# Attention start-up reordered on three engines: first-half scores, modulation columns, gate-B broadcast, second-half projections and weight decoding

A Trainium2 kernel in raw Bass, reviewed for correctness before it was run.

## The reference

~~~python
import numpy as np
import jax
import jax.numpy as jnp
def _softmax(x, axis=-1):
    return jax.nn.softmax(x, axis=axis)
def _gelu(x):
    return jax.nn.gelu(x, approximate=True)
def _silu(x):
    return jax.nn.silu(x)
def _sigmoid(x):
    return jax.nn.sigmoid(x)
def _layernorm(x, axis=-1, eps=1e-05):
    m = jnp.mean(x, axis=axis, keepdims=True)
    v = jnp.var(x, axis=axis, keepdims=True)
    return (x - m) / jnp.sqrt(v + eps)
def _scatter_add(tgt, idx, src, axis=0):
    return tgt.at[idx].add(src)
def _segment_sum(src, seg, n):
    return jax.ops.segment_sum(src, seg, n)
kernel_name = 'mk_adaln_d1_jaxref_r8_cd9d0f'
def setup_inputs(seed: int=0):
    np.random.seed(seed)
    _w = jnp.asarray
    def _L0_attn_setup():
        import jax, jax.numpy as jnp
        import numpy as np
        B, T, D_MODEL = (4, 512, 256)
        D_LATENT = 64
        D_COMP = 32
        THETA = 10000.0
        LN_EPS = 1e-05
        def _rope_tables(seq_len: int, dim: int):
            inv_freq = 1.0 / THETA ** (jnp.arange(0, dim, 2, dtype=jnp.float32) / dim)
            freqs = jnp.arange(seq_len, dtype=jnp.float32)[:, None] * inv_freq[None, :]
            cos = jnp.concatenate([jnp.cos(freqs), jnp.cos(freqs)], axis=-1)
            sin = jnp.concatenate([jnp.sin(freqs), jnp.sin(freqs)], axis=-1)
            return (cos, sin)
        def _rotate_half(x):
            x1, x2 = jnp.split(x, 2, axis=-1)
            return jnp.concatenate([-x2, x1], axis=-1)
        key = jax.random.key(seed)
        ks = jax.random.split(key, 8)
        s = 0.02
        return {'x': jax.random.normal(ks[0], (B, T, D_MODEL), dtype=jnp.float32), 'W_to_kv': jax.random.normal(ks[1], (D_LATENT, D_MODEL), dtype=jnp.float32) * s, 'W_compress': jax.random.normal(ks[2], (D_COMP, D_LATENT), dtype=jnp.float32) * s, 'ln_gamma': jnp.ones((D_COMP,), dtype=jnp.float32), 'ln_beta': jnp.zeros((D_COMP,), dtype=jnp.float32), 'W_q_comp': jax.random.normal(ks[3], (D_COMP, D_COMP), dtype=jnp.float32) * s, 'W_kv_comp': jax.random.normal(ks[4], (2 * D_COMP, D_COMP), dtype=jnp.float32) * s, 'W_comp2lat': jax.random.normal(ks[5], (D_LATENT, D_COMP), dtype=jnp.float32) * s, 'W_out_res': jnp.zeros((D_MODEL, D_LATENT), dtype=jnp.float32), 'b_out_res': jnp.zeros((D_MODEL,), dtype=jnp.float32)}
    _L0_attn_in = _L0_attn_setup()
    def _L0_ffn_setup():
        import jax, jax.numpy as jnp
        import numpy as np
        BLOCK_SIZE = 32
        HIDDEN_SIZE = 256
        MLP_DIM = 2048
        NVFP4_LUT = jnp.array([0.0, 0.5, 1.0, 1.5, 2.0, 3.0, 4.0, 6.0, 0.0, -0.5, -1.0, -1.5, -2.0, -3.0, -4.0, -6.0], dtype=jnp.float32)
        def dequant_nvfp4(W_packed, scales, block=BLOCK_SIZE):
            N = W_packed.shape[0]
            low = W_packed & 15
            high = W_packed >> 4 & 15
            idx = jnp.stack([low, high], axis=-1).reshape(N, -1)
            vals = NVFP4_LUT[idx]
            K = vals.shape[1]
            vals = vals.reshape(N, K // block, block) * scales[:, :, None]
            return vals.reshape(N, K)
        key = jax.random.key(seed)
        ks = jax.random.split(key, 7)
        x = jax.random.normal(ks[0], (4, 32, HIDDEN_SIZE), dtype=jnp.float32)
        gate_W_packed = jax.random.randint(ks[1], (MLP_DIM, HIDDEN_SIZE // 2), 0, 32, dtype=jnp.int32)
        gate_scales = jax.random.uniform(ks[2], (MLP_DIM, HIDDEN_SIZE // BLOCK_SIZE), dtype=jnp.float32) * 0.1 + 0.001
        up_W_packed = jax.random.randint(ks[3], (MLP_DIM, HIDDEN_SIZE // 2), 0, 32, dtype=jnp.int32)
        up_scales = jax.random.uniform(ks[4], (MLP_DIM, HIDDEN_SIZE // BLOCK_SIZE), dtype=jnp.float32) * 0.1 + 0.001
        down_W_packed = jax.random.randint(ks[5], (HIDDEN_SIZE, MLP_DIM // 2), 0, 32, dtype=jnp.int32)
        down_scales = jax.random.uniform(ks[6], (HIDDEN_SIZE, MLP_DIM // BLOCK_SIZE), dtype=jnp.float32) * 0.1 + 0.001
        return {'x': x, 'gate_W_packed': gate_W_packed, 'gate_scales': gate_scales, 'up_W_packed': up_W_packed, 'up_scales': up_scales, 'down_W_packed': down_W_packed, 'down_scales': down_scales}
    _L0_ffn_in = _L0_ffn_setup()
    _L0_c = _w((lambda *s: np.random.randn(*s).astype(np.float32) * 0.05)(1, 256))
    _L0_wmod = _w((lambda *s: np.random.randn(*s).astype(np.float32) * 0.05)(256, 6 * 256) * 256 ** (-0.5))
    _d = {'L0_attn_x': _L0_attn_in['x'], 'L0_attn_W_to_kv': _L0_attn_in['W_to_kv'], 'L0_attn_W_compress': _L0_attn_in['W_compress'], 'L0_attn_ln_gamma': _L0_attn_in['ln_gamma'], 'L0_attn_ln_beta': _L0_attn_in['ln_beta'], 'L0_attn_W_q_comp': _L0_attn_in['W_q_comp'], 'L0_attn_W_kv_comp': _L0_attn_in['W_kv_comp'], 'L0_attn_W_comp2lat': _L0_attn_in['W_comp2lat'], 'L0_attn_W_out_res': _L0_attn_in['W_out_res'], 'L0_attn_b_out_res': _L0_attn_in['b_out_res'], 'L0_ffn_gate_W_packed': _L0_ffn_in['gate_W_packed'], 'L0_ffn_gate_scales': _L0_ffn_in['gate_scales'], 'L0_ffn_up_W_packed': _L0_ffn_in['up_W_packed'], 'L0_ffn_up_scales': _L0_ffn_in['up_scales'], 'L0_ffn_down_W_packed': _L0_ffn_in['down_W_packed'], 'L0_ffn_down_scales': _L0_ffn_in['down_scales'], 'L0_c': _L0_c, 'L0_wmod': _L0_wmod}
    _x0 = _d['L0_attn_x']
    _d['L0_attn_x'] = jax.random.normal(jax.random.fold_in(jax.random.key(seed), 1), (1, 1024, 256), dtype=_x0.dtype)
    del _x0
    return _d
def reference(L0_attn_x, L0_attn_W_to_kv, L0_attn_W_compress, L0_attn_ln_gamma, L0_attn_ln_beta, L0_attn_W_q_comp, L0_attn_W_kv_comp, L0_attn_W_comp2lat, L0_attn_W_out_res, L0_attn_b_out_res, L0_ffn_gate_W_packed, L0_ffn_gate_scales, L0_ffn_up_W_packed, L0_ffn_up_scales, L0_ffn_down_W_packed, L0_ffn_down_scales, L0_c, L0_wmod):
    def _L0_attn_ref(x, W_to_kv, W_compress, ln_gamma, ln_beta, W_q_comp, W_kv_comp, W_comp2lat, W_out_res, b_out_res):
        import jax, jax.numpy as jnp
        import numpy as np
        B, T, D_MODEL = (4, 512, 256)
        D_LATENT = 64
        D_COMP = 32
        THETA = 10000.0
        LN_EPS = 1e-05
        def _rope_tables(seq_len: int, dim: int):
            inv_freq = 1.0 / THETA ** (jnp.arange(0, dim, 2, dtype=jnp.float32) / dim)
            freqs = jnp.arange(seq_len, dtype=jnp.float32)[:, None] * inv_freq[None, :]
            cos = jnp.concatenate([jnp.cos(freqs), jnp.cos(freqs)], axis=-1)
            sin = jnp.concatenate([jnp.sin(freqs), jnp.sin(freqs)], axis=-1)
            return (cos, sin)
        def _rotate_half(x):
            x1, x2 = jnp.split(x, 2, axis=-1)
            return jnp.concatenate([-x2, x1], axis=-1)
        Bx, Tx, _ = x.shape
        dc = W_compress.shape[0]
        kv_latent = x @ W_to_kv.T
        c = kv_latent @ W_compress.T
        mu = jnp.mean(c, axis=-1, keepdims=True)
        var = jnp.mean((c - mu) ** 2, axis=-1, keepdims=True)
        ch = (c - mu) * jax.lax.rsqrt(var + LN_EPS) * ln_gamma + ln_beta
        q = ch @ W_q_comp.T
        kv = ch @ W_kv_comp.T
        k, v = jnp.split(kv, 2, axis=-1)
        cos, sin = _rope_tables(Tx, dc)
        q = q * cos + _rotate_half(q) * sin
        k = k * cos + _rotate_half(k) * sin
        scale = 1.0 / jnp.sqrt(jnp.float32(dc))
        scores = jnp.einsum('btd,bsd->bts', q, k) * scale
        causal = jnp.tril(jnp.ones((Tx, Tx), dtype=bool))
        scores = jnp.where(causal[None], scores, jnp.float32(-1e+30))
        attn = jax.nn.softmax(scores, axis=-1)
        o = jnp.einsum('bts,bsd->btd', attn, v)
        z = o @ W_comp2lat.T
        out = z @ W_to_kv + z @ W_out_res.T + b_out_res
        return out
    def _L0_ffn_ref(x, gate_W_packed, gate_scales, up_W_packed, up_scales, down_W_packed, down_scales):
        import jax, jax.numpy as jnp
        import numpy as np
        BLOCK_SIZE = 32
        HIDDEN_SIZE = 256
        MLP_DIM = 2048
        NVFP4_LUT = jnp.array([0.0, 0.5, 1.0, 1.5, 2.0, 3.0, 4.0, 6.0, 0.0, -0.5, -1.0, -1.5, -2.0, -3.0, -4.0, -6.0], dtype=jnp.float32)
        def dequant_nvfp4(W_packed, scales, block=BLOCK_SIZE):
            N = W_packed.shape[0]
            low = W_packed & 15
            high = W_packed >> 4 & 15
            idx = jnp.stack([low, high], axis=-1).reshape(N, -1)
            vals = NVFP4_LUT[idx]
            K = vals.shape[1]
            vals = vals.reshape(N, K // block, block) * scales[:, :, None]
            return vals.reshape(N, K)
        B, S, H = x.shape
        xt = x.reshape(B * S, H)
        Wg = dequant_nvfp4(gate_W_packed, gate_scales)
        Wu = dequant_nvfp4(up_W_packed, up_scales)
        Wd = dequant_nvfp4(down_W_packed, down_scales)
        gate = jnp.einsum('th,nh->tn', xt, Wg)
        up = jnp.einsum('th,nh->tn', xt, Wu)
        gelu = jnp.tanh(0.7978845608028654 * (gate + 0.044715 * gate ** 3)) * gate * 0.5 + gate * 0.5
        inter = gelu * up
        out = jnp.einsum('tn,hn->th', inter, Wd)
        return out.reshape(B, S, H)
    x = L0_attn_x
    mod = (_silu(L0_c) @ L0_wmod).reshape(L0_c.shape[0], 6, 1, -1)
    sa, ca, ga, sb, cb, gb = (mod[:, 0], mod[:, 1], mod[:, 2], mod[:, 3], mod[:, 4], mod[:, 5])
    ga = (2 * (ga >= 0) - 1) * jnp.maximum(jnp.abs(ga), 0.25)
    gb = (2 * (gb >= 0) - 1) * jnp.maximum(jnp.abs(gb), 0.25)
    h = _layernorm(x, axis=-1) * (1 + ca) + sa
    x = x + ga * _L0_attn_ref(h, L0_attn_W_to_kv, L0_attn_W_compress, L0_attn_ln_gamma, L0_attn_ln_beta, L0_attn_W_q_comp, L0_attn_W_kv_comp, L0_attn_W_comp2lat, L0_attn_W_out_res, L0_attn_b_out_res)
    h = _layernorm(x, axis=-1) * (1 + cb) + sb
    x = x + gb * _L0_ffn_ref(h, L0_ffn_gate_W_packed, L0_ffn_gate_scales, L0_ffn_up_W_packed, L0_ffn_up_scales, L0_ffn_down_W_packed, L0_ffn_down_scales)
    return x
_drawn_inputs = setup_inputs
def setup_inputs(seed=0):
    import zlib
    import numpy as np
    out = dict(_drawn_inputs(seed))
    spreads = {'L0_attn_ln_gamma': (1.0, 0.6),
     'L0_attn_ln_beta': (0.0, 0.8),
     'L0_attn_W_out_res': (0.0, 0.8),
     'L0_attn_b_out_res': (0.0, 0.267)}
    factors = {'L0_attn_W_to_kv': 8.0,
     'L0_attn_W_compress': 8.0,
     'L0_attn_W_q_comp': 8.0,
     'L0_attn_W_kv_comp': 8.0,
     'L0_attn_W_comp2lat': 8.0}
    for name, (base, spread) in spreads.items():
        noise = np.random.default_rng([zlib.crc32(name.encode()), seed]).standard_normal(out[name].shape)
        drawn = base * np.exp(spread * noise) if base else spread * noise
        out[name] = jnp.asarray(drawn.astype(out[name].dtype))
    for name, factor in factors.items():
        out[name] = (out[name] * factor).astype(out[name].dtype)
    return out
~~~

## The kernel before

This version passed the check below.

Parts that the change does not touch are left out, as marked.

~~~python
from contextlib import ExitStack
import numpy as np
import concourse.bass as bass
from concourse import mybir
from concourse.alu_op_type import AluOpType as ALU
ACT = mybir.ActivationFunctionType
AX_X = mybir.AxisListType.X
F32 = mybir.dt.float32
F32R = mybir.dt.float32r
F16 = mybir.dt.float16
BF16 = mybir.dt.bfloat16
I32 = mybir.dt.int32
P = 128
T, D = 1024, 256
DLAT, DC = 64, 32
FF = 2048
TILES = T // P
HALF = 512
HT = HALF // P
KT = D // P
GROUPS = FF // (2 * P)
UNITS = 2 * GROUPS
WORDS = 3 * 2 * P
BLOCK = 32
REP = BLOCK // 2
EPS = 1e-5
SCALE = float(1.0 / np.sqrt(np.float32(DC)))
RSQRT_SEED = float(0x5F3759DF)
FP16_BIAS = 2.0 ** 14
C_ID, C_SELQ, C_SELK, C_MASK, C_MASKT, C_QM = 0, P, 2 * P, 3 * P, 4 * P, 5 * P
C_KM, C_OM, C_WM, C_N = C_QM + 1, C_QM + 2, C_QM + 3, C_QM + 4
A_KV, A_OUT, A_LAT, A_CMP, A_N = 0, D, 2 * D, 2 * D + 4 * DC, 2 * D + 5 * DC
QK = 3 * DC
OW = D + 2
B_QK, B_V, B_GAMMA, B_BETA, B_N = 0, 4 * DC, 5 * DC, 5 * DC + 1, 5 * DC + 2
SA, CA, GA, SB, CB, GB = range(6)
M_SA, M_CA, M_SB, M_CB, M_N = 0, 2, 4, 6, 8
RING = 3
N_LN1, N_LNC, N_LN2 = 0, 2, 4
DECODE_STEPS = 7
EARLY = 2
POOL_UNITS = 2 * (GROUPS - 1)
STEPS_AT_START = 11
H0_BLOCK = 5
H1_UNIT = 12
def build_block(nc, x, wmod, c_col, attn64, attn32, b_out, consts, rope, packed, scales, out):
    with ExitStack() as ctx:
        def sb(name, shape, dt=F32):
            return ctx.enter_context(nc.sbuf_tensor(name, shape, dt))
        def sem(name):
            return ctx.enter_context(nc.semaphore(name))
        ps = ctx.enter_context(nc.psum_tensor("ps", [P, 8, 512], F32))
        MODA_B, GA_B, WC_B, WO_B = 4, 5, 6, 7
        GATE, UP, Y = 0, 1, 2
        xres = sb("xres", [P, TILES, D])
        wmod_sb = sb("wmod_sb", [P, KT, 6 * D])
        c_sb = sb("c_sb", [P, KT])
        a64 = sb("a64", [DLAT, A_N])
# ... lines 59 to 66 left out
        silu_t = sb("silu_t", [P, 3, KT])
        silu = sb("silu", [P, KT])
        mods = sb("mods", [P, M_N])
        ga_t = sb("ga_t", [P, 2, D])
        ga_b = sb("ga_b", [P, D])
        gab = sb("gab", [P, D])
        gb_b = sb("gb_b", [P, D])
        wsum = sb("wsum", [DLAT, D])
        wo = sb("wo", [P, D])
        wo_hi = sb("wo_hi", [P, D], F32R)
        WOS = sb("WOS", [P, OW], F32R)
# ... lines 78 to 94 left out
        QS = sb("QS", [P, 2, HALF], F32R)
        KS = sb("KS", [P, T], F32R)
        VS = sb("VS", [P, TILES, 2, P], F32R)
# ... lines 98 to 100 left out
        PF = sb("PF", [P, RING, HALF])
        PH = sb("PH", [P, RING, HALF], F32R)
        PL = sb("PL", [P, RING, HALF], F32R)
        o_hi = sb("o_hi", [P, HALF], F32R)
        OS = sb("OS", [P, HALF], F32R)
        H = sb("H", [P, 2, 2, 2, HALF], F32R)
        dec_a = sb("dec_a", [P, WORDS], I32)
        dec_b = sb("dec_b", [P, WORDS], I32)
        WS = sb("WS", [P, 2, 2, 2, 3, 2 * P], F32R)
        wmod_flat = wmod_sb[:].rearrange("p k n -> p (k n)")
        gel = wmod_flat[:, 0:2 * HALF].rearrange("p (b n) -> p b n", b=2)
        inter = wmod_flat[:, 2 * HALF:4 * HALF].rearrange("p (b n) -> p b n", b=2)
        ys = wmod_flat[:, 4 * HALF:6 * HALF].rearrange("p (j d) -> p j d", j=HT)
        IS = sb("IS", [P, 2, 2, HALF], F32R)
# ... lines 115 to 131 left out
        modb_done = sem("modb_done")
        gb_done = sem("gb_done")
        gb_out = sem("gb_out")
        bias_done = sem("bias_done")
        sa_ready = sem("sa_ready")
        wcm_ready = sem("wcm_ready")
        wo_ready = sem("wo_ready")
        gab_ready = sem("gab_ready")
        modb_ready = sem("modb_ready")
# ... lines 141 to 149 left out
        cht_done = sem("cht_done")
        cht_ready = sem("cht_ready")
        qk_done = sem("qk_done")
        qkv_done = sem("qkv_done")
# ... lines 154 to 199 left out
        def v_views(h):
            v_ps = bank(4 * h + 1, HT * DC).rearrange("p (j d) -> p j d", j=HT).unsqueeze(2).to_broadcast([P, HT, 3, DC])
            return v_ps, [VS[:, HT * h:HT * (h + 1), a, 0:QK].rearrange("p j (r d) -> p j r d", r=3) for a in range(2)]
        def inter_low(engine, n, b, later=True):
# ... lines 204 to 213 left out
        def _(sp):
            sp.dma_start(xres[:, 0:HT, :], x_d[:, 0:HT, :]).then_inc(x_in[0], 16)
            sp.dma_start(cst[:], consts).then_inc(cst_in, 16)
            sp.dma_start(wmod_sb[:, :, 0:2 * D], wmod_d[:, :, 0:2 * D]).then_inc(wmod_in[0], 16)
            sp.dma_start(xres[:, HT:, :], x_d[:, HT:, :]).then_inc(x_in[1], 16)
            sp.dma_start(wmod_sb[:, :, 2 * D:], wmod_d[:, :, 2 * D:]).then_inc(wmod_in[1], 16)
            sp.dma_start(rope_sb[:], rope).then_inc(rope_in, 16)
            for g in range(GROUPS):
                sp.dma_start(wbuf[:, g, 0, :].bitcast(I32), packed[g]).then_inc(grp_in[g], 16)
                sp.dma_start(wbuf[:, g, 1, :],
                             scales[g].unsqueeze(1).to_broadcast([P // REP, REP, WORDS])
                             ).then_inc(grp_in[g], 16)
            for i in range(0, TILES, 2):
# ... lines 227 to 230 left out
        def _(act):
            act.dma_start(c_sb[:], c_col).then_inc(c_in, 16)
            act.dma_start(a64[:], attn64).then_inc(a64_in, 16)
            act.dma_start(a32[:], attn32).then_inc(a32_in, 16)
            act.dma_start(bout_sb[:], b_out.unsqueeze(0).to_broadcast([P, D])).then_inc(bout_in, 16)
            act.wait_ge(c_in, 16)
            act.activation(silu_t[:, 0, :], c_sb[:], ACT.Exp, scale=-1.0).then_inc(silu_exp, 1)
            def norm1_out(h):
# ... lines 239 to 241 left out
                for k in range(KT):
                    act.activation(xnT[:, k, :], bank(4 * h + k), ACT.Copy).then_inc(t1_ready, 1)
            def qk_high(h):
                act.wait_ge(sel_done, h + 1)
                if h == 1:
                    act.wait_ge(qk_ready, 2)
                for j in range(2):
                    act.activation(qk_h[:, j, :], bank(4 * h + 2 + j), ACT.Copy).then_inc(qk_hi, 1)
            def v_high(h):
                act.wait_ge(qkv_done, h + 1)
                v_ps, (v_hi, _) = v_views(h)
                act.activation(v_hi, v_ps, ACT.Copy).then_inc(v_hi_ready, 1)
            def max_rows(h):
                act.wait_ge(m_done, h + 1)
                act.activation(QS[QK:P, h, :], bank(4 * h + 3, HALF, QK, P), ACT.Copy, scale=1.0 / DC).then_inc(m_ready, 1)
            def exps(h, first, last):
                for b, k in blocks(h)[first:last]:
                    c0 = first_col(h, b)
# ... lines 260 to 263 left out
                    src = ps[:, 4 * h + b % 3, c0:HALF]
                    act.activation(PF[:, k % RING, c0:], src, ACT.Exp, scale=SCALE).then_inc(p_full, 1)
                    act.activation(PH[:, k % RING, c0:], src, ACT.Exp, scale=SCALE).then_inc(p_hi, 1)
            def out_high(h):
                act.wait_ge(pv_done, all_blocks(h))
                if h == 1:
                    act.wait_ge(o_ready, 1)
                act.activation(o_hi[:], bank(4 * h + 3), ACT.Copy).then_inc(o_hi_ready, 1)
            def stage_h(h, parts):
                act.wait_ge(t2_done, h + 1)
                act.wait_ge(modb_ready, 2)
                act.wait_ge(c_done, 2)
                if h == 1:
                    act.wait_ge(h_lo, 2)
                for e in parts:
                    act.activation(hfull[:, e, :], bank(4 * h + e), ACT.Identity, bias=mods[:, M_SB + e:M_SB + e + 1],
                                   scale=mods[:, M_CB + e:M_CB + e + 1]).then_inc(h_full, 1)
                for e in parts:
                    act.wait_ge(h_full, 2 * h + e + 1)
                    act.activation(H[:, h, 0, e, :], hfull[:, e, :], ACT.Copy).then_inc(h_hi, 1)
            def split_gu(G, g, static=True):
                if static and G < GROUPS:
                    act.wait_ge(dec_done, G + 1)
                if not static or G >= 2:
                    act.wait_ge(up_done, 2 * G - 2)
                par = G % 2 if static else g[1]
                src = wgroup(g if static else g[0])
                act.activation(WS[:, par, 0, :, 0:2, :], src[:, :, 0:2, :], ACT.Copy).then_inc(wgu_hi, 1)
            def split_d(G, g, static=True):
                if not static or G >= 2:
                    act.wait_ge(down_done, 2 * G - 2)
                par = G % 2 if static else g[1]
                src = wgroup(g if static else g[0])
                act.activation(WS[:, par, 0, :, 2, :], src[:, :, 2, :], ACT.Copy).then_inc(wd_hi, 1)
            def gelu(n, b, later=True):
                act.wait_ge(gate_done, n + 1)
                if later:
                    act.wait_ge(inter_done, n - 1)
                act.activation(gel[:, b, :], bank(unit_banks(n)[0]), ACT.Gelu_apprx_tanh).then_inc(gelu_done, 1)
            def inter_hi(n, b, later=True):
                act.wait_ge(inter_done, n + 1)
                if later:
                    act.wait_ge(down_done, n - 1)
                act.activation(IS[:, b, 0, :], inter[:, b, :], ACT.Copy).then_inc(i_hi, 1)
            norm1_out(0)
            v_high(0)
            qk_high(0)
            norm1_out(1)
            act.wait_ge(gb_done, 1)
            act.activation(gb_b[:], bank(WO_B)[:, D:2 * D], ACT.Copy).then_inc(gb_out, 1)
            max_rows(0)
            exps(0, 0, 3)
            split_gu(0, 0)
            split_d(0, 0)
            v_high(1)
            exps(0, 3, HT)
            out_high(0)
            qk_high(1)
            split_gu(1, 1)
            split_d(1, 1)
            max_rows(1)
            exps(1, 0, H0_BLOCK)
            stage_h(0, (0, 1))
            exps(1, H0_BLOCK, 2 * HT)
            for n in range(UNITS + 2):
                G = n // 2 + 1
                if n % 2 == 0 and G > 1:
                    split_gu(G, G % GROUPS)
                gelu(n, n % 2, n >= 2)
                if n == 0:
                    out_high(1)
                inter_hi(n, n % 2, n >= 2)
                if n % 2 and G > 1:
                    split_d(G, G % GROUPS)
                if n in (H1_UNIT, H1_UNIT + 1):
                    stage_h(1, (n - H1_UNIT,))
            with act.Fori(0, 3) as it:
                for j in range(4):
                    k = 2 + j // 2
                    if j % 2 == 0:
                        split_gu(2 * it + (GROUPS + k), (2 * it + k, k % 2), static=False)
                    n = 4 * it + (UNITS + 2 + j)
                    gelu(n, j % 2)
                    inter_hi(n, j % 2)
                    if j % 2:
                        split_d(2 * it + (GROUPS + k), (2 * it + k, k % 2), static=False)
            for n in range(2 * UNITS - 2, 2 * UNITS):
                gelu(n, n % 2)
                inter_hi(n, n % 2)
        @block.gpsimd
        def _(pool):
            pool.memset(idle[:], 0.0).then_inc(idle_ready, 1)
            for q, (dst, value) in enumerate(((power[:], -0.5), (KS[QK:P, :].bitcast(F32), 1.0),
                                              (VS[:, :, 0, QK:P].bitcast(F32), 1.0), (VS[:, :, 1, QK:P].bitcast(F32), 0.0),
                                              (WOS[:, D:OW].bitcast(F32), 0.0),
                                              (WOS[QK:P, D:D + 1].bitcast(F32), 2.0 / DC))):
                if q:
                    pool.wait_ge(ones_ready, q)
                pool.memset(dst, value).then_inc(ones_ready, 1)
            pool.wait_ge(ones_ready, 6)
            def rsqrt(k):
                pool.wait_ge(var_ready[k], 1)
                pool.tensor_tensor(rstd[:, k, :], var[:, k, :], power[:], ALU.pow).then_inc(rstd_ready[k], 1)
            def add_bias(h):
                pool.wait_ge(gab_ready, 1)
# ... lines 369 to 396 left out
            for n in range(POOL_UNITS):
                G = n // 2 + 1
# ... lines 399 to 410 left out
        def _(dve):
# ... lines 412 to 447 left out
            def compress(h):
                dve.wait_ge(c_done, h + 1)
                link(dve.tensor_tensor(cc[:, h], bank(4 * h + 2, HT * DC).rearrange("p (j d) -> p j d", j=HT),
                                       cbias[:].unsqueeze(1).to_broadcast([P, HT, DC]), ALU.add))
                link(dve.tensor_tensor(csq[:, h], cc[:, h], cc[:, h], ALU.mult))
                link(dve.tensor_reduce(var[:, N_LNC + h, :], csq[:, h], AX_X, ALU.add))
                dve.tensor_scalar(var[:, N_LNC + h, :], var[:, N_LNC + h, :], 1.0 / DC, EPS,
                                  ALU.mult, ALU.add).then_inc(var_ready[N_LNC + h], 1)
            def normc(h):
                dve.wait_ge(rstd_ready[N_LNC + h], 1)
                dve.tensor_tensor(csq[:, h], cc[:, h], rstd[:, N_LNC + h, :].unsqueeze(2).to_broadcast([P, HT, DC]),
                                  ALU.mult).then_inc(chat_ready, 1)
            def gamma_beta(h):
# ... lines 461 to 464 left out
                dve.tensor_scalar(chT[:], bank(4 * h + 3, HALF, 0, DC), a32[:, B_GAMMA:B_GAMMA + 1],
                                  a32[:, B_BETA:B_BETA + 1], ALU.mult, ALU.add).then_inc(cht_ready, 1)
            def rotate(h):
                dve.wait_ge(qk_done, h + 1)
# ... lines 469 to 482 left out
            def row_max(h, first, last):
# ... lines 484 to 489 left out
                if h and last == len(pieces(h)):
                    dve.wait_ge(s_max, base + last)
                    dve.tensor_reduce(nmax[:, HT:], nmax_p[:], AX_X, ALU.min).then_inc(nm_ready, 1)
            def probs_low(h, first, last):
                for b, k in blocks(h)[first:last]:
                    c0 = first_col(h, b)
# ... lines 496 to 499 left out
                    dve.tensor_tensor(PL[:, k % RING, c0:], PF[:, k % RING, c0:], PH[:, k % RING, c0:].bitcast(F32),
                                      ALU.subtract).then_inc(p_lo, 1)
            def out_stack(h):
                dve.wait_ge(o_hi_ready, h + 1)
                if h == 1:
                    dve.wait_ge(ao_done, HT)
                dve.scalar_tensor_tensor(OS[:], o_hi[:].bitcast(F32), cst[:, C_OM:C_OM + 1], bank(4 * h + 3),
                                         ALU.mult, ALU.add).then_inc(o_ready, 1)
            def residual1(h, tiles):
                dve.wait_ge(xres_ready, h + 1)
                for j in tiles:
# ... lines 511 to 515 left out
            def h_low(h, parts):
                for e in parts:
                    dve.wait_ge(h_hi, 2 * h + e + 1)
                    dve.tensor_tensor(H[:, h, 1, e, :], hfull[:, e, :], H[:, h, 0, e, :].bitcast(F32),
                                      ALU.subtract).then_inc(h_lo, 1)
            def decode(g, first=0, last=DECODE_STEPS):
                bits = wbuf[:, g, 0, :].bitcast(I32)
                vals = dec_a[:].bitcast(F16).rearrange("p (n e) -> p n e", e=2)
# ... lines 524 to 527 left out
                for s in range(first, last):
# ... lines 529 to 546 left out
                    else:
                        dve.scalar_tensor_tensor(wbuf[:, g, 1, :], vals[:, :, 1], FP16_BIAS, wbuf[:, g, 1, :],
                                                 ALU.mult, ALU.mult).then_inc(dec_done, 1)
            def decode_more(first, last):
                for s in range(first, min(last, DECODE_STEPS * (GROUPS - EARLY))):
                    decode(EARLY + s // DECODE_STEPS, s % DECODE_STEPS, s % DECODE_STEPS + 1)
            def steps_before(n):
                return STEPS_AT_START + n if n <= 3 else STEPS_AT_START + 3 + 7 * (n - 3) // 2
# ... lines 555 to 561 left out
            def scale_out(h):
                for j in range(HT):
# ... lines 564 to 567 left out
                    src = ps[:, Y + j // 2, D * (j % 2):D * (j % 2 + 1)]
                    dve.tensor_tensor(ys[:, j, :], src, gb_b[:], ALU.mult).then_inc(ys_ready, 1)
                    if h == 1 and j:
                        residual2(h, j - 1)
# ... lines 572 to 576 left out
            dve.wait_ge(silu_exp, 1)
            link(dve.tensor_scalar(silu_t[:, 1, :], silu_t[:, 0, :], 1.0, None, ALU.add))
            link(dve.reciprocal(silu_t[:, 2, :], silu_t[:, 1, :]))
            dve.tensor_tensor(silu[:], c_sb[:], silu_t[:, 2, :], ALU.mult).then_inc(silu_ready, 1)
            norm1(0)
            dve.wait_ge(wc_done, 1)
            wc_ps = bank(WC_B, KT * DC).rearrange("p (k d) -> p k d", k=KT)
            link(dve.tensor_reduce(wc_mean[:], wc_ps, AX_X, ALU.add))
            link(dve.tensor_scalar(wc_mean[:], wc_mean[:], 1.0 / DC, None, ALU.mult))
            link(dve.tensor_tensor(wcc[:], wc_ps, wc_mean[:].unsqueeze(2).to_broadcast([P, KT, DC]), ALU.subtract))
            stats1(1)
            dve.wait_ge(moda_done, 1)
            dve.tensor_copy(mods[:, M_SA:M_SA + KT], bank(MODA_B)[:, M_SA:M_SA + KT]).then_inc(sa_ready, 1)
            link(dve.tensor_scalar(mods[:, M_CA:M_CA + KT], bank(MODA_B)[:, M_CA:M_CA + KT], 1.0, None, ALU.add))
            for k in range(KT):
                dve.tensor_scalar(wcm[:, k, :], wcc[:, k, :], mods[:, M_CA + k:M_CA + k + 1], None,
                                  ALU.mult).then_inc(wcm_ready, 1)
            def gate_floor(dst, src, tmp):
                link(dve.tensor_scalar(tmp[:, 0, :], src, 0.0, 2.0, ALU.is_ge, ALU.mult))
                link(dve.tensor_scalar(tmp[:, 0, :], tmp[:, 0, :], -1.0, None, ALU.add))
                link(dve.tensor_tensor(tmp[:, 1, :], src, tmp[:, 0, :], ALU.mult))
                link(dve.scalar_tensor_tensor(dst, tmp[:, 1, :], 0.25, tmp[:, 0, :], ALU.max, ALU.mult))
            dve.wait_ge(bias_done, 1)
            link(dve.tensor_copy(cbias[:], bank(WC_B)[:, 64:64 + DC]))
            norm1(1)
            compress(0)
            decode(0, 0, 2)
            normc(0)
            decode(0, 2, 4)
            gamma_beta(0)
            decode(0, 4, 5)
            rotate(0)
            dve.wait_ge(ga_done, 1)
            gate_floor(ga_b[:], bank(GA_B, D), ga_t)
            dve.wait_ge(bout_in, 16)
            dve.tensor_tensor(gab[:], ga_b[:], bout_sb[:], ALU.mult).then_inc(gab_ready, 1)
            split_v(0)
            split_qk(0)
            dve.wait_ge(wo_done, 1)
            link(dve.tensor_tensor(wo[:], bank(WO_B, D), ga_b[:], ALU.mult))
            link(dve.tensor_copy(wo_hi[:], wo[:]))
            dve.scalar_tensor_tensor(WOS[:, 0:D], wo_hi[:].bitcast(F32), cst[:, C_WM:C_WM + 1], wo[:],
                                     ALU.mult, ALU.add).then_inc(wo_ready, 1)
            dve.wait_ge(modb_done, 1)
            modb = bank(WC_B)[:, D:D + M_N]
            dve.tensor_copy(mods[:, M_SB:M_SB + KT], modb[:, M_SB:M_SB + KT]).then_inc(modb_ready, 1)
            dve.tensor_scalar(mods[:, M_CB:M_CB + KT], modb[:, M_CB:M_CB + KT], 1.0, None, ALU.add).then_inc(modb_ready, 1)
            row_max(0, 0, HT)
            compress(1)
            decode(0, 5)
            normc(1)
            probs_low(0, 0, 1)
            gamma_beta(1)
            probs_low(0, 1, 3)
            decode(1, 0, 2)
            rotate(1)
            split_v(1)
            decode(1, 2, 4)
            probs_low(0, 3, HT)
            decode(1, 4)
            out_stack(0)
            decode_more(0, 2)
            split_qk(1)
            row_max(1, 0, len(pieces(1)))
            residual1(0, range(HT))
            probs_low(1, 0, 1)
            stats2(0)
            probs_low(1, 1, 3)
            norm2(0, range(HT))
            probs_low(1, 3, H0_BLOCK)
            decode_more(2, 5)
            h_low(0, (0, 1))
            for b in range(H0_BLOCK, 2 * HT):
                probs_low(1, b, b + 1)
                decode_more(b, b + 1)
            decode_more(8, STEPS_AT_START)
            for n in range(UNITS + 2):
                inter_full(n, n % 2, n >= 2)
                if n == 0:
                    out_stack(1)
                elif n >= POOL_UNITS:
                    if n == POOL_UNITS:
                        dve.wait_ge(i_lo, n)
                    inter_low(dve, n, n % 2)
                if n < 2:
                    residual1(1, (2 * n, 2 * n + 1))
                elif n == 2:
                    stats2(1)
                elif n in (H1_UNIT - 3, H1_UNIT - 2):
                    first = 2 * (n - H1_UNIT + 3)
                    norm2(1, (first, first + 1))
                elif n in (H1_UNIT + 1, H1_UNIT + 2):
                    h_low(1, (n - H1_UNIT - 1,))
                elif n == UNITS - 1:
                    gate_floor(gb_b[:], gb_b[:], ga_t)
                decode_more(steps_before(n), steps_before(n + 1))
            scale_out(0)
            for j in range(HT):
                residual2(0, j)
            with dve.Fori(0, 3) as it:
                for j in range(4):
                    n = 4 * it + (UNITS + 2 + j)
                    inter_full(n, j % 2)
                    inter_low(dve, n, j % 2)
            for n in range(2 * UNITS - 2, 2 * UNITS):
                inter_full(n, n % 2)
                inter_low(dve, n, n % 2)
            scale_out(1)
            residual2(1, HT - 1)
        @block.tensor
        def _(pe):
            def mm(o, lhsT, rhs, start=True, stop=True):
                return pe.matmul(o, lhsT, rhs, start=start, stop=stop)
            def products(o, pairs):
                for k, (a, b) in enumerate(pairs):
                    last = mm(o, a, b, k == 0, k == len(pairs) - 1)
                return last
            def mod_columns(o, vec, paired):
                for k in range(KT):
                    base = vec * D + (k if paired else k * P)
                    step = 2 if paired else 1
                    for kt in range(KT):
                        last = mm(o[:, k:k + 1], wmod_sb[:, kt, base:base + step * (P - 1) + 1:step],
                                  silu[:, kt:kt + 1], kt == 0, kt == KT - 1)
                return last
            def stay_warm(b, count):
                for _ in range(count):
                    mm(bank(b), idle[:, 0:P], idle[:])
            pe.wait_ge(idle_ready, 1)
            stay_warm(WC_B, 14)
            pe.wait_ge(a64_in, 16)
            for k in range(KT):
                last = mm(bank(WC_B)[:, DC * k:DC * (k + 1)], a64[:, A_KV + P * k:A_KV + P * (k + 1)],
                          a64[:, A_CMP:A_CMP + DC])
            last.then_inc(wc_done, 1)
            pe.wait_ge(wsum_ready, 1)
            mm(bank(WO_B, D), a64[:, A_LAT:A_LAT + 4 * DC], wsum[:]).then_inc(wo_done, 1)
            stay_warm(MODA_B, 5)
            pe.wait_ge(silu_ready, 1)
            pe.wait_ge(wmod_in[0], 16)
            mod_columns(bank(MODA_B)[:, M_SA:M_SA + KT], SA, False)
            mod_columns(bank(MODA_B)[:, M_CA:M_CA + KT], CA, False).then_inc(moda_done, 1)
            def transpose1(h):
                pe.wait_ge(cst_in, 16)
                if h == 1:
                    pe.wait_ge(wcm_ready, KT)
                    pe.wait_ge(gab_ready, 1)
                for j in range(HT):
                    pe.wait_ge(x1n_ready, HT * h + j + 1)
                    for k in range(KT):
                        last = pe.transpose(ps[:, 4 * h + k, P * j:P * (j + 1)], xn[:, h, j, P * k:P * (k + 1)], ident)
                last.then_inc(t1_done, 1)
            def project_c(h):
                if h == 1:
                    pe.wait_ge(modb_ready, 2)
                pe.wait_ge(wcm_ready, KT)
                pe.wait_ge(t1_ready, KT * (h + 1))
                for j in range(HT):
                    last = products(ps[:, 4 * h + 2, DC * j:DC * (j + 1)],
                                    [(xnT[:, k, P * j:P * (j + 1)], wcm[:, k, :]) for k in range(KT)])
                last.then_inc(c_done, 1)
            def transpose_c(h):
                pe.wait_ge(chat_ready, h + 1)
                if h == 1:
                    pe.wait_ge(gb_out, 1)
                for j in range(HT):
                    last = pe.transpose(ps[0:DC, 4 * h + 3, P * j:P * (j + 1)], csq[:, h, j, :], ident)
                last.then_inc(cht_done, 1)
            def project_qkv(h):
                pe.wait_ge(cht_ready, h + 1)
                pe.wait_ge(a32_in, 16)
                mm(bank(4 * h), a32[:, B_QK:B_QK + 4 * DC], chT[:]).then_inc(qk_done, 1)
                for j in range(HT):
                    last = mm(ps[:, 4 * h + 1, DC * j:DC * (j + 1)], chT[:, P * j:P * (j + 1)], a32[:, B_V:B_V + DC])
                last.then_inc(qkv_done, 1)
            def stack_qk(h):
                pe.wait_ge(prod_ready, h + 1)
                mm(bank(4 * h + 2), cst[:, C_SELQ:C_SELQ + P], prod[:])
                mm(bank(4 * h + 3), cst[:, C_SELK:C_SELK + P], prod[:]).then_inc(sel_done, 1)
            def scores(h, first, last):
                pe.wait_ge(qk_ready, 2 * (h + 1))
                pe.wait_ge(bf_ready, 2)
                pe.wait_ge(v_ready, h + 1)
                base = len(pieces(0)) * h
                for q in range(first, last):
                    j, c0, c1 = pieces(h)[q]
                    if q >= 3:
                        pe.wait_ge(s_max, base + q - 2)
                    i = HT * h + j
                    o = bank(4 * h + q % 3, c1 - c0)
                    diag = c1 == P * (i + 1)
                    last = mm(o, QS[0:QK, h, P * j:P * (j + 1)], KS[0:QK, c0:c1], True, not diag)
                    if diag:
                        last = mm(o[:, c1 - c0 - P:], identb[:], maskb[:, 0, :], False, True)
                    last.then_inc(s_done, 1)
            def max_rows(h):
                if h == 0:
                    pe.wait_ge(s_max, len(pieces(0)))
                else:
                    pe.wait_ge(nm_ready, 1)
                for j in range(HT):
                    i = HT * h + j
                    last = mm(ps[QK:P, 4 * h + 3, P * j:P * (j + 1)], nmax[:, i:i + 1].to_broadcast([P, DC]), ident)
                last.then_inc(m_done, 1)
            def key_scores(h, b, k):
                c0 = first_col(h, b)
                pe.wait_ge(m_ready, h + 1)
                pe.wait_ge(ones_ready, 6)
                if b >= 3:
                    pe.wait_ge(p_full, k - 2)
                    pe.wait_ge(p_hi, k - 2)
                diag = b >= HT * h
                last = mm(ps[:, 4 * h + b % 3, c0:HALF], KS[:, P * b:P * (b + 1)], QS[:, h, c0:], True, not diag)
# ... lines 790 to 792 left out
            def attend(h, b, k):
# ... lines 794 to 799 left out
                last.then_inc(pv_done, 1)
            def output(h):
                pe.wait_ge(o_ready, h + 1)
                pe.wait_ge(wo_ready, 1)
                for j in range(HT):
                    mm(ps[:, 4 * h + j, 0:OW], OS[:, P * j:P * (j + 1)], WOS[:]).then_inc(ao_done, 1)
# ... lines 806 to 808 left out
                    for k in range(KT):
                        last = pe.transpose(ps[:, 4 * h + k, P * j:P * (j + 1)], xn[:, h, j, P * k:P * (k + 1)], ident)
                last.then_inc(t2_done, 1)
            def gate_up(n, G, h, par, e, first=False, later=True):
                banks = unit_banks(n)
                if first:
                    pe.wait_ge(h_hi, 2 * (h + 1))
                    pe.wait_ge(h_lo, 2 * (h + 1))
                if e == 0:
                    pe.wait_ge(wgu_hi, G + 1)
                    pe.wait_ge(wgu_lo, G + 1)
                for m, (dst, done) in enumerate(zip(banks, (gate_done, up_done))):
                    if later:
                        pe.wait_ge((gelu_done, inter_done)[m], n)
                    products(bank(dst), [(WS[:, par, a, k, m, P * e:P * (e + 1)], H[:, h, b, k, :])
                                         for a, b in ((0, 0), (0, 1), (1, 0)) for k in range(2)]).then_inc(done, 1)
            def down(n, G, h, par, e, first=False, last=False, any_h=None):
                pe.wait_ge(i_hi, n + 1)
                if e == 0:
                    pe.wait_ge(wd_hi, G + 1)
                    pe.wait_ge(wd_lo, G + 1)
                if first and h == 1:
                    pe.wait_ge(ys_ready, HT)
                for m in range(2):
                    for q, (a, b) in enumerate(((0, 0), (1, 0), (0, 1))):
                        if b and m == 0:
                            pe.wait_ge(i_lo, n + 1)
                        for j in range(2):
                            ins = mm(ps[:, Y + m, D * j:D * (j + 1)], IS[:, e, b, P * (2 * m + j):P * (2 * m + j + 1)],
                                     WS[:, par, a, e, 2, :], first and q == j == 0, last and q == 2 and j == 1)
                    if last and m == 0:
                        ins.then_inc(half_done, 1)
                ins.then_inc(down_done, 1)
            transpose1(0)
            stay_warm(2, 4)
            pe.wait_ge(sa_ready, 1)
            products(bank(WC_B)[:, 64:64 + DC], [(mods[:, M_SA + k:M_SA + k + 1].to_broadcast([P, P]), wcc[:, k, :])
                                               for k in range(KT)]).then_inc(bias_done, 1)
            project_c(0)
            pe.wait_ge(wmod_in[1], 16)
            products(bank(GA_B, D), [(silu[:, k:k + 1].to_broadcast([P, P]), wmod_sb[:, k, GA * D:(GA + 1) * D])
                                   for k in range(KT)]).then_inc(ga_done, 1)
            stay_warm(3, 4)
            transpose_c(0)
            stay_warm(0, 3)
            project_qkv(0)
            stack_qk(0)
            transpose1(1)
            for m, vec in ((M_SB, SB), (M_CB, CB)):
                last = mod_columns(bank(WC_B)[:, D + m:D + m + KT], vec, True)
            last.then_inc(modb_done, 1)
            stay_warm(0, 4)
            scores(0, 0, HT)
            pe.wait_ge(wo_ready, 1)
            products(bank(WO_B)[:, D:2 * D], [(silu[:, k:k + 1].to_broadcast([P, P]), wmod_sb[:, k, GB * D:(GB + 1) * D])
                                              for k in range(KT)]).then_inc(gb_done, 1)
            project_c(1)
            max_rows(0)
            key_scores(0, 0, 0)
            key_scores(0, 1, 1)
            transpose_c(1)
            key_scores(0, 2, 2)
            attend(0, 0, 0)
            key_scores(0, 3, 3)
            attend(0, 1, 1)
            project_qkv(1)
            attend(0, 2, 2)
            attend(0, 3, 3)
            stack_qk(1)
            output(0)
            scores(1, 0, len(pieces(1)))
            max_rows(1)
            for b, k in blocks(1):
                key_scores(1, b, k)
                if b >= 2:
                    attend(1, b - 2, k - 2)
                if b == H0_BLOCK - 1:
                    transpose2(0)
            gate_up(0, 0, 0, 0, 0, first=True, later=False)
            attend(1, b - 1, k - 1)
            attend(1, b, k)
            for n in range(1, UNITS + 3):
                gate_up(n, n // 2, n // UNITS, n // 2 % 2, n % 2, first=n == UNITS, later=n > 1)
                if n == 1:
                    output(1)
                elif n == H1_UNIT:
                    transpose2(1)
                d = n - 2
                if d >= 0:
                    down(d, d // 2, d // UNITS, d // 2 % 2, d % 2, first=d % UNITS == 0, last=d == UNITS - 1)
            with pe.Fori(0, 3) as it:
                for j in range(4):
                    u, d = 3 + j, 1 + j
                    gate_up(4 * it + (UNITS + u), 2 * it + (GROUPS + u // 2), 1, u // 2 % 2, u % 2)
                    down(4 * it + (UNITS + d), 2 * it + (GROUPS + d // 2), 1, d // 2 % 2, d % 2)
            n = 2 * UNITS - 1
            gate_up(n, n // 2, 1, n // 2 % 2, 1)
            for d in (n - 2, n - 1, n):
                down(d, d // 2, 1, d // 2 % 2, d % 2, last=d == n)
def kernel(**inputs):
    import concourse.bacc as bacc
    from concourse.bass_utils import run_bass_kernel_spmd as run
    a = {k: np.asarray(v) for k, v in inputs.items()}
    f32 = np.float32
    consts = np.zeros((P, C_N), f32)
    eye = np.eye(P, dtype=f32)
    consts[:, C_ID:C_ID + P] = eye
    for r in range(3):
        for d in range(DC):
            consts[d, C_SELQ + DC * r + d] = consts[2 * DC + d, C_SELQ + DC * r + d] = 1
            consts[DC + d, C_SELK + DC * r + d] = consts[3 * DC + d, C_SELK + DC * r + d] = 1
    consts[:, C_MASK:C_MASK + P] = np.triu(np.full((P, P), -1e30, f32), 1)
    consts[:, C_MASKT:C_MASKT + P] = np.tril(np.full((P, P), -1e30, f32), -1)
    consts[2 * DC:QK, C_QM] = -1
    consts[DC:2 * DC, C_KM] = -1
    consts[DC:2 * DC, C_OM] = -1
    consts[QK + DC // 2:, C_OM] = -1
    consts[2 * DC:QK, C_WM] = -1
# ... lines 927 to 957 left out
    args = [nc.dram_tensor(k, v.shape, mybir.dt.from_np(v.dtype), kind="ExternalInput").ap() for k, v in ins.items()]
    out = nc.dram_tensor("out", (1, T, D), F32, kind="ExternalOutput").ap()
# ... lines 960 to 962 left out
~~~

## The change

The change aims to shorten the stretch between the first half's query/key stack and the second half's scores. PE issues the first half's scores as soon as they are ready and moves the SB/CB modulation columns behind them. The gate-B product moves into the middle of first-half attention, reusing columns 0 to 255 of bank 7. ACT, DVE and the weight decoding are reordered to match, so that first-half softmax and output come before second-half projection work.

~~~diff
--- before.py
+++ after.py
@@ -308,17 +308,16 @@
             norm1_out(0)
             v_high(0)
             qk_high(0)
             norm1_out(1)
+            max_rows(0)
+            exps(0, 0, HT)
             act.wait_ge(gb_done, 1)
-            act.activation(gb_b[:], bank(WO_B)[:, D:2 * D], ACT.Copy).then_inc(gb_out, 1)
-            max_rows(0)
-            exps(0, 0, 3)
+            act.activation(gb_b[:], bank(WO_B, D), ACT.Copy).then_inc(gb_out, 1)
+            out_high(0)
+            v_high(1)
             split_gu(0, 0)
             split_d(0, 0)
-            v_high(1)
-            exps(0, 3, HT)
-            out_high(0)
             qk_high(1)
             split_gu(1, 1)
             split_d(1, 1)
             max_rows(1)
@@ -621,31 +620,32 @@
             modb = bank(WC_B)[:, D:D + M_N]
             dve.tensor_copy(mods[:, M_SB:M_SB + KT], modb[:, M_SB:M_SB + KT]).then_inc(modb_ready, 1)
             dve.tensor_scalar(mods[:, M_CB:M_CB + KT], modb[:, M_CB:M_CB + KT], 1.0, None, ALU.add).then_inc(modb_ready, 1)
             row_max(0, 0, HT)
+            decode(0, 5)
             compress(1)
-            decode(0, 5)
+            decode(1, 0, 2)
             normc(1)
             probs_low(0, 0, 1)
             gamma_beta(1)
             probs_low(0, 1, 3)
-            decode(1, 0, 2)
+            decode(1, 2, 3)
+            probs_low(0, 3, HT)
+            decode(1, 3, 4)
+            out_stack(0)
             rotate(1)
             split_v(1)
-            decode(1, 2, 4)
-            probs_low(0, 3, HT)
-            decode(1, 4)
-            out_stack(0)
-            decode_more(0, 2)
+            residual1(0, range(HT))
+            decode(1, 4, 5)
             split_qk(1)
             row_max(1, 0, len(pieces(1)))
-            residual1(0, range(HT))
+            decode(1, 5)
             probs_low(1, 0, 1)
             stats2(0)
             probs_low(1, 1, 3)
             norm2(0, range(HT))
             probs_low(1, 3, H0_BLOCK)
-            decode_more(2, 5)
+            decode_more(0, 5)
             h_low(0, (0, 1))
             for b in range(H0_BLOCK, 2 * HT):
                 probs_low(1, b, b + 1)
                 decode_more(b, b + 1)
@@ -737,9 +737,9 @@
                 last.then_inc(c_done, 1)
             def transpose_c(h):
                 pe.wait_ge(chat_ready, h + 1)
                 if h == 1:
-                    pe.wait_ge(gb_out, 1)
+                    pe.wait_ge(wo_ready, 1)
                 for j in range(HT):
                     last = pe.transpose(ps[0:DC, 4 * h + 3, P * j:P * (j + 1)], csq[:, h, j, :], ident)
                 last.then_inc(cht_done, 1)
             def project_qkv(h):
@@ -853,30 +853,31 @@
             stay_warm(0, 3)
             project_qkv(0)
             stack_qk(0)
             transpose1(1)
+            stay_warm(0, 2)
+            scores(0, 0, HT)
             for m, vec in ((M_SB, SB), (M_CB, CB)):
                 last = mod_columns(bank(WC_B)[:, D + m:D + m + KT], vec, True)
             last.then_inc(modb_done, 1)
-            stay_warm(0, 4)
-            scores(0, 0, HT)
-            pe.wait_ge(wo_ready, 1)
-            products(bank(WO_B)[:, D:2 * D], [(silu[:, k:k + 1].to_broadcast([P, P]), wmod_sb[:, k, GB * D:(GB + 1) * D])
-                                              for k in range(KT)]).then_inc(gb_done, 1)
+            max_rows(0)
             project_c(1)
-            max_rows(0)
             key_scores(0, 0, 0)
             key_scores(0, 1, 1)
             transpose_c(1)
             key_scores(0, 2, 2)
             attend(0, 0, 0)
             key_scores(0, 3, 3)
             attend(0, 1, 1)
-            project_qkv(1)
+            pe.wait_ge(cht_ready, 2)
+            products(bank(WO_B, D), [(silu[:, k:k + 1].to_broadcast([P, P]), wmod_sb[:, k, GB * D:(GB + 1) * D])
+                                     for k in range(KT)]).then_inc(gb_done, 1)
             attend(0, 2, 2)
             attend(0, 3, 3)
+            project_qkv(1)
+            output(0)
+            pe.wait_ge(gb_out, 1)
             stack_qk(1)
-            output(0)
             scores(1, 0, len(pieces(1)))
             max_rows(1)
             for b, k in blocks(1):
                 key_scores(1, b, k)
~~~

## The check

The check is the build for the chip, then a run in the instruction-level simulator with its race detector on. The run must end, and the outputs must be finite and agree with the reference within bounds. The ways it can end:

A. it passes
B. a data race: two accesses to the same memory (SBUF, PSUM or DRAM) that nothing orders, a PSUM bank conflict among them
C. a semaphore race: a wait that different increments can meet, or an increment or clear that is not ordered with a wait and can change what the wait sees
D. deadlock or hang: instructions wait on each other for ever, whether the build finds the cycle, the simulator stops, or the run times out
E. NaN or inf turns up in an output or on the way
F. wrong values: finite, but they differ from the reference by more than the check allows
G. a read of memory that was never written or still holds another tile's data, or an access out of bounds
H. the build refuses the kernel: no space, an operand or instruction that the hardware rules do not allow, or a check of the builder such as low-precision accumulation
I. the chip stops the program with an error

## The review, before the run

**Bank 7 (`WO_B`).** Its users, in order:
- The early `wo` product is read by DVE before `wo_ready`, and `transpose_c(1)` now waits for that with `pe.wait_ge(wo_ready, 1)`.
- `gamma_beta(1)` reads the transposes and raises `cht_ready` to 2. PE waits `pe.wait_ge(cht_ready, 2)` before the gate-B product overwrites columns 0 to 255.
- ACT copies that product and raises `gb_out`. PE waits for it before `stack_qk(1)` writes the bank.

Every reuse is ordered.

**Bank 6 (`WC_B`).** The SB/CB columns sit at 256 to 263 and `project_c(1)` writes columns 0 to 127. It keeps `pe.wait_ge(modb_ready, 2)`, so DVE has finished reading. Safe.

**Banks 4 and 5.** `project_qkv(1)` runs later than before, still after `project_c(1)`, which waits `t1_ready` at 4. `output(0)` writes banks 0 to 3 after `o_ready`. Safe.

**`wmod_sb` aliases.** `gel`, `inter` and `ys` overlay the GB columns. `gelu(0)` needs `gate_done`, which PE raises after the gate-B product. Safe.

**Decode order.** Group 0 finishes with `decode(0, 5)`. Group 1 runs 0-2, 2-3, 3-4, 4-5, then 5 to the end: seven steps. `decode_more` then covers 0-5, 5-8 and 8-11. No step is lost or doubled, and `dec_a`/`dec_b` never hold two groups at once.

**Waits later in attention.** ACT waits `gb_done` after all four first-half exponentials. Those need key block 3 and presumably `pv_done` 1, and PE issues both before the gate-B product. `out_stack(0)` precedes `rotate(1)` on DVE, and `project_qkv(1)` precedes `output(0)` on PE. `residual1(0)` needs `output(0)`, which needs only `o_ready` and `wo_ready`. No cycle here.

**First-half scores against the modulation columns: least trusted.** PE now runs `scores(0, 0, HT)` before the `mod_columns` loop that ends in `last.then_inc(modb_done, 1)`.

`scores` rotates over three banks, `4 * h + q % 3`, and has `if q >= 3: pe.wait_ge(s_max, base + q - 2)`. With h = 0, `base` is 0 and q runs 0, 1, 2, 3. The fourth piece returns to bank 0 and waits for `s_max` ≥ 1.

`s_max` counts pieces reduced by DVE's `row_max`. Its body is partly hidden, but the waits on `len(pieces(0))` and `base + last` fix that meaning. The first call is `row_max(0, 0, HT)`. In the DVE stream it still comes after `dve.wait_ge(modb_done, 1)` and the two `mods` writes. No hunk moves that wait; the DVE hunk opens on the line just below it.

The trace with values:
- PE issues q = 0, 1, 2, then stops at q = 3 with `s_max` = 0.
- DVE finishes `wo_ready`, then stops at `modb_done` = 0.
- PE raises `modb_done` only after q = 3. DVE raises `s_max` only after `modb_done`.

Each engine runs its own stream in order, so neither can step past its wait. No other visible code calls `row_max(0, ...)` or increments `modb_done`. ACT is stuck at `max_rows(0)` waiting on `m_done`.

In the old order `modb_done` was raised before the scores, so the same three-bank wait was harmless. Deferring DVE's `modb_done` wait and `mods` writes until after `row_max(0, 0, HT)` would break the cycle. So would issuing only three score pieces before the columns.

**Before the stall.** Up to q = 2 the only new facts are two warm-up matmuls instead of four on bank 0 and the absence of the modulation columns. `stack_qk(0)` already waited for `prod_ready`, so bank 0 is free. No new race, uninitialised read or illegal operand appears earlier.

**Build and numerics.** The gate-B product keeps its operands and shape; only its PSUM columns change. Arithmetic is unchanged.

Chances: A 3%, B 2%, C 1%, D 91%, E 0.5%, F 1%, G 0.5%, H 0.5%, I 0.5%.

Forecast: D

## The result

The version deadlocked.

~~~text
DeadlockException: Deadlock detected!
simulate(): machine quiescent with 60 timeline(s) still parked — deadlock:
  core 0 I-104: parked on SemWait { wait: SyncWait { sync_type: semaphore, id: 172, ant_name: Some("m_done"), wait_mode: sem_ge_imm, wait_value: Some(1), wait_reg: None }, receive_overhead_ns: 8 }
  core 0 I-106: parked on DeviceAcquire { device: Engine { engine: Activation, component: WAIT_STAGE }, role: OTHER, parts: DeviceParts { mask: 65535, mode: 0 } }
  core 0 I-107: parked on DeviceAcquire { device: Engine { engine: Activation, component: WAIT_STAGE }, role: OTHER, parts: DeviceParts { mask: 65535, mode: 0 } }
  core 0 I-109: parked on DeviceAcquire { device: Engine { engine: Activation, component: WAIT_STAGE }, role: OTHER, parts: DeviceParts { mask: 65535, mode: 0 } }
  core 0 I-110: parked on DeviceAcquire { device: Engine { engine: Activation, component: WAIT_STAGE }, role: OTHER, parts: DeviceParts { mask: 65535, mode: 0 } }
  core 0 I-112: parked on DeviceAcquire { device: Engine { engine: Activation, component: WAIT_STAGE }, role: OTHER, parts: DeviceParts { mask: 65535, mode: 0 } }
  core 0 I-113: parked on DeviceAcquire { device: Engine { engine: Activation, component: WAIT_STAGE }, role: OTHER, parts: DeviceParts { mask: 65535, mode: 0 } }
  core 0 I-116: parked on DeviceAcquire { device: Engine { engine: Activation, component: WAIT_STAGE }, role: OTHER, parts: DeviceParts { mask: 65535, mode: 0 } }
  core 0 I-1363: parked on DeviceAcquire { device: Engine { engine: PE, component: WAIT_STAGE }, role: OTHER, parts: DeviceParts { mask: 65535, mode: 0 } }
  core 0 I-1363: parked on SemWait { wait: SyncWait { sync_type: semaphore, id: 170, ant_name: Some("s_max"), wait_mode: sem_ge_imm, wait_value: Some(1), wait_reg: None }, receive_overhead_ns: 29 }
  core 0 I-1364: parked on DeviceAcquire { device: Engine { engine: PE, component: WAIT_STAGE }, role: OTHER, parts: DeviceParts { mask: 65535, mode: 0 } }
  core 0 I-1365: parked on DeviceAcquire { device: Engine { engine: PE, component: WAIT_STAGE }, role: OTHER, parts: DeviceParts { mask: 65535, mode: 0 } }
  core 0 I-1366: parked on DeviceAcquire { device: Engine { engine: PE, component: WAIT_STAGE }, role: OTHER, parts: DeviceParts { mask: 65535, mode: 0 } }
  core 0 I-1367: parked on DeviceAcquire { device: Engine { engine: PE, component: WAIT_STAGE }, role: OTHER, parts: DeviceParts { mask: 65535, mode: 0 } }
  core 0 I-1368: parked on DeviceAcquire { device: Engine { engine: PE, component: WAIT_STAGE }, role: OTHER, parts: DeviceParts { mask: 65535, mode: 0 } }
[cut]
~~~

## The repair

A later version passed the same check. Against the failing version:

~~~diff
--- before.py
+++ after.py
@@ -610,23 +610,23 @@
             dve.wait_ge(bout_in, 16)
             dve.tensor_tensor(gab[:], ga_b[:], bout_sb[:], ALU.mult).then_inc(gab_ready, 1)
             split_v(0)
             split_qk(0)
             dve.wait_ge(wo_done, 1)
             link(dve.tensor_tensor(wo[:], bank(WO_B, D), ga_b[:], ALU.mult))
             link(dve.tensor_copy(wo_hi[:], wo[:]))
             dve.scalar_tensor_tensor(WOS[:, 0:D], wo_hi[:].bitcast(F32), cst[:, C_WM:C_WM + 1], wo[:],
                                      ALU.mult, ALU.add).then_inc(wo_ready, 1)
+            row_max(0, 0, HT)
             dve.wait_ge(modb_done, 1)
             modb = bank(WC_B)[:, D:D + M_N]
             dve.tensor_copy(mods[:, M_SB:M_SB + KT], modb[:, M_SB:M_SB + KT]).then_inc(modb_ready, 1)
             dve.tensor_scalar(mods[:, M_CB:M_CB + KT], modb[:, M_CB:M_CB + KT], 1.0, None, ALU.add).then_inc(modb_ready, 1)
-            row_max(0, 0, HT)
             decode(0, 5)
             compress(1)
             decode(1, 0, 2)
             normc(1)
             probs_low(0, 0, 1)
             gamma_beta(1)
             probs_low(0, 1, 3)
             decode(1, 2, 3)
             probs_low(0, 3, HT)
~~~

## Which parts matter

Each of these was run through the same check:

- only the part of the repair at lines 619 to 619 (from `dve.wait_ge(modb_done, 1)`) of the failing version: failed with a data race ("RaceCondition: Single-core race (core 0) / WRITE(nmax) without proper synchronization with prior op READ(nmax) which is PE instruction #99, but this WRITE is only synchronized with PE instructions through #98. / Prior Instruction I-1382 :  PE Matmult wait:S[s_max]>=4 out=[dt.float32@ps_set+394752:[[4096, 32], [1, 128]]] in=[dt.float32@cst_set:[[644, 128], [1, 128]], dt.float32@nmax_set:[[8, 128], [0, 32]]] start_tensor_calc=True stop_tensor_calc=True tile_size=(128, 32) tile_position=(0, 96) ")
- only the part of the repair at lines 623 to 623 (from `row_max(0, 0, HT)`) of the failing version: deadlocked, as before

## Why

The fault is a cycle between PE and DVE. It was made by moving `scores(0, 0, HT)` on PE ahead of the loop that ends in `last.then_inc(modb_done, 1)`.

Code order on PE is now `transpose1(1)`, `stay_warm(0, 2)`, `scores(0, 0, HT)`, the two `mod_columns` calls with `modb_done`, then `max_rows(0)`. Code order on DVE, untouched at this point, is the `wo_ready` write, `dve.wait_ge(modb_done, 1)`, the two `mods` writes, then `row_max(0, 0, HT)`.

`scores` places its pieces in three banks, `bank(4 * h + q % 3, c1 - c0)`. From the fourth piece on it runs `pe.wait_ge(s_max, base + q - 2)`. With h = 0, `base` is 0, so q = 3 waits for `s_max` at 1. That is the only `s_max` wait in `scores(0, 0, HT)`, and its value matches the tool: I-1363 is parked on `s_max` with `wait_value: Some(1)`.

DVE's row-maximum pass releases a bank by raising `s_max`, and its first call lies behind the wait on `modb_done`. PE raises `modb_done` only after q = 3 has been issued. So PE waits for DVE's `row_max(0, 0, HT)`, and DVE waits for PE's modulation columns. Neither engine can step past its own wait.

ACT is a victim. It reaches `max_rows(0)` and waits for `m_done` at 1 (I-104), which PE raises in its own `max_rows(0)`, after the columns.

Before the change, PE raised `modb_done` before issuing any score, so the same three-bank wait could be met.

The repair moves `row_max(0, 0, HT)` above `dve.wait_ge(modb_done, 1)`. The `s_max` increments of that pass then no longer lie behind `modb_done`. The first reduction frees bank 0, q = 3 issues, PE goes on to the columns and `modb_done`, and DVE writes `mods`.

The runs of the parts separate the two lines:
- The added line alone gets past this deadlock. It leaves `row_max(0, 0, HT)` in the stream twice, and the run fails on a race: a write to `nmax` against PE's read of it. That read is the matmul waiting `s_max` ≥ 4, which fits PE's `max_rows(0)`. The second pass comes after `modb_done`, which PE raises just before `max_rows(0)`, so nothing shown orders the repeated write after those reads.
- The deleted line alone leaves the cycle. DVE still stops at `modb_done`, and no first-half row maximum is left to raise `s_max`.

Both lines are therefore needed. The added one breaks the cycle, and the deleted one keeps the move from becoming a duplicate. This is a cure: it changes the order that caused the wait. The repair leaves the rest of the change as it was, including bank 7, the decode order and the ACT order, and that version passes.

Issuing `scores(0, 0, 3)`, then the columns, then `scores(0, 3, HT)` should also break the cycle (not run).

The printed list of parked instructions is cut before any DVE entry, and the body of `row_max` is left out. DVE's stop at `modb_done` is thus read from the code and supported by the repair, not shown by the tool.

## On a chip

It would hang on a chip as well. The Trainium skill's page "Debugging Trainium Hangs" names unsatisfiable semaphore waits as a cause of hangs, and its TensorE page says matmuls stay in program order with only weight loads pulled ahead, so PE would not run the later columns to raise `modb_done`. No run on a chip is shown.

## The review in hindsight

The review was right in letter and cause. The deciding step was to put a value on the wait in `scores`: "The fourth piece returns to bank 0 and waits for `s_max` ≥ 1." It then looked for who raises `s_max` and found that call below an unmoved line: "In the DVE stream it still comes after `dve.wait_ge(modb_done, 1)` and the two `mods` writes."

The diff alone does not show that wait. The DVE hunk opens one line beneath it, so the review had to go back to the full DVE stream. The tool's `s_max` value of 1, and ACT parked on `m_done`, are both in its text.

Its first proposed cure, deferring the `modb_done` wait and the `mods` writes until after `row_max(0, 0, HT)`, is the order the repair produces. Its second, three score pieces before the columns, is not run. Two side details were loose, and neither changes a conclusion. `gel` covers flat columns 0 to 1023 of `wmod_sb`, so `inter` and `ys` overlay the GB columns but `gel` does not. The SB/CB columns sit at 260 to 263 of bank 6; 256 to 263 is the span of the `modb` view. On the cause, it said openly that the body of `row_max` is partly hidden and took the meaning of `s_max` from the visible waits.

## What to carry to other kernels

When work on one engine is moved ahead of a semaphore increment, list what that work waits for. Then check in the other engine's stream whether the increment it needs lies behind a wait on the one just delayed. A loop that rotates over fewer buffers than it has pieces can hide such a wait in its later trips, so work out the first trip that reuses a buffer. When a repair moves a call, remove the old one too: the run that kept both traded the deadlock for a race.
